# A change to a kernel

A Trainium2 kernel in raw Bass. Each change is traced through the code before it is run; then its result is given, and at the end why.

## The inputs

From the reference program:

~~~python
kernel_name = 'mk_vit_tower_d2_tok_img512_r4_c2bea9'
~~~

The reference program's inputs, by name, type and shape:

~~~text
x: float32 [32, 3, 96, 96]
L0_tok_W_main: float32 [64, 768]
L0_tok_b_main: float32 [64]
L0_tok_W_sx: float32 [16, 768]
L0_tok_b_sx: float32 [16]
L0_tok_W_sy: float32 [16, 768]
L0_tok_b_sy: float32 [16]
L0_tok_ln_g: float32 [128]
L0_tok_ln_b: float32 [128]
L0_attn_Wq: float32 [128, 128]
L0_attn_Wk: float32 [128, 128]
L0_attn_Wv: float32 [128, 128]
L0_attn_Wo: float32 [128, 128]
L0_attn_W1: float32 [512, 128]
L0_attn_b1: float32 [512]
L0_attn_W2: float32 [128, 512]
L0_attn_b2: float32 [128]
L0_attn_g1: float32 [128]
L0_attn_be1: float32 [128]
L0_attn_g2: float32 [128]
L0_attn_be2: float32 [128]
L0_ffn_W1: float32 [128, 128]
L0_ffn_b1: float32 [128]
L0_ffn_W2: float32 [128, 128]
L0_ffn_b2: float32 [128]
L1_attn_K1_w: float32 [128, 128]
L1_attn_K1_b: float32 [128]
L1_attn_Q1_w: float32 [128, 128]
L1_attn_K2_w: float32 [128, 128]
L1_attn_K2_b: float32 [128]
L1_attn_Q2_w: float32 [128, 128]
L1_attn_V_w: float32 [128, 128]
L1_attn_lambda_q1: float32 [8, 1]
L1_attn_lambda_k1: float32 [8, 1]
L1_attn_lambda_q2: float32 [8, 1]
L1_attn_lambda_k2: float32 [8, 1]
L1_attn_gn_w: float32 [128]
L1_attn_gn_b: float32 [128]
L1_attn_out_w: float32 [128, 128]
L1_attn_out_b: float32 [128]
L1_ffn_ln1_g: float32 [128]
L1_ffn_ln1_b: float32 [128]
L1_ffn_wq: float32 [128, 128]
L1_ffn_wk: float32 [128, 128]
L1_ffn_wv: float32 [128, 128]
L1_ffn_wo: float32 [128, 128]
L1_ffn_ln2_g: float32 [128]
L1_ffn_ln2_b: float32 [128]
L1_ffn_wr: float32 [128, 64]
L1_ffn_w1: float32 [64, 128, 512]
L1_ffn_b1: float32 [64, 512]
L1_ffn_w2: float32 [64, 512, 128]
L1_ffn_b2: float32 [64, 128]
~~~

## The kernel

This version passes the check below. Parts that the changes do not touch are left out, as marked.

~~~python
from contextlib import ExitStack
import numpy as np
import concourse.bass as bass
from concourse import mybir
ALU = mybir.AluOpType
ACT = mybir.ActivationFunctionType
F32 = mybir.dt.float32
BF16 = mybir.dt.bfloat16
U32 = mybir.dt.uint32
AX_X = mybir.AxisListType.X
D = 128
H = 8
HD = D // H
QUADS = 4
IMG = 32
CH, PX, GRID = 3, 16, 6
SEQ = GRID * GRID
T = IMG * SEQ
NB = 4
IB = IMG // NB
TB = T // NB
TP = 96
TPB = TB // TP
NT = T // TP
PAIRS = IB // 2
HALF = 64
SROWS = HALF + SEQ
F0 = 512
FC = F0 // D
E, FF = 64, 512
# ... lines 31 to 39 stand in the diff
NOWHERE = 1.0e6
GSIZE = D // 4 * SEQ
# ... lines 42 to 48 stand in the diff
BLOCKS = {}
_at = 0
for _name, _n in (("tok", 6), ("L0_attn_Wq", 1), ("L0_attn_Wq_rot", 1), ("L0_attn_Wk", 1), ("L0_attn_Wk_rot", 1),
                  ("L0_attn_Wv", 1), ("L0_attn_Wo", 1), ("L0_attn_W1", FC), ("L0_attn_W2", FC),
# ... lines 53 to 64 left out
def constants():
    c = np.zeros((D, CONST_COLS), np.float32)
    def put(name, value):
        a, n = CONST[name]
        value = np.asarray(value, np.float32)
        c[:value.shape[0], a:a + n] = value
# ... lines 71 to 81 left out
    put("parity", np.stack([(f // HD) % 2 == 0, (f // HD) % 2 == 1], 1))
    half = HD // 2
    inv = (np.float32(1.0) / np.float32(10000.0) ** (np.arange(0, HD, 2, dtype=np.float32) / np.float32(HD)))
    angle = (np.arange(SEQ, dtype=np.float32)[:, None] * inv.astype(np.float32)[None, :]).astype(np.float32)
    d = f % HD
# ... lines 87 to 99 stand in the diff
    put = {"const": constants()}
    x = ins["x"].reshape(NB, IB, CH, GRID, PX, GRID, PX).transpose(2, 4, 6, 0, 1, 3, 5)
    put["patches"] = x.reshape(6, D, NB, TB).transpose(1, 2, 0, 3)
    hp = PX // 2
# ... lines 104 to 119 left out
    bias = np.stack([np.stack([ins["L0_tok_b_sx" if q < 2 else "L0_tok_b_sy"], ins["L0_tok_b_main"][PX * q:PX * q + PX]])
# ... lines 121 to 130 left out
ORDER_FOUND = """
# ... lines 132 to 148 left out
    dif_sums2:2 gn_sum:1 moe_turn:0 dif_mix:2 gn_center:1 dif_v:3 gn_var:1 gn_rstd:1 gn_apply:1 dif_scores:3
    dif_out:1 moe_norm_a:1 dif_flip:2 moe_norm_b:1 dif_scores2:3 dif_pv:2 moe_qk:0 dif_sums:3 moe_turn:1 gn_sum:2
    dif_sums2:3 gn_center:2 moe_qk:1 dif_mix:3 moe_v:0 dif_flip:3 gn_var:2 gn_rstd:2 gn_apply:2 moe_scores:0
    dif_pv:3 dif_out:2 moe_v:1 gn_sum:3 moe_norm_a:2 moe_sums:0 gn_center:3 moe_norm_b:2 moe_scores:1 dif_base:3
# ... lines 153 to 162 stand in the diff
JOBS = {"tok_z": 1, "tok_shift": 1, "tok_turn": 1,
        "src_turn": 1, "rope_qk": 4, "rope_v": 2, "rope_flip": PAIRS, "rope_pv": 1, "rope_out": 1,
# ... lines 165 to 199 stand in the diff
    out_count_stages = ("rope_out", "net_out", "mix_out", "dif_out", "moe_out")
    def counts(names):
        found = {}
        for stage, b in ORDER:
# ... lines 204 to 206 left out
    normed_count = {(s.split("_")[0], b): n for (s, b), n in counts([p + "_norm_b" for p in normed_parts]).items()}
# ... lines 208 to 215 left out
    with ctx:
        def sb(name, shape, dt=F32):
            return ctx.enter_context(nc.sbuf_tensor(name, shape, dt))
        def sem(name):
            return ctx.enter_context(nc.semaphore(name))
        SC = PAIRS * 2 * SEQ
        scores = ctx.enter_context(nc.psum_tensor("scores", [D, QUADS, 512], F32))
        banks = [ctx.enter_context(nc.psum_tensor(f"bank{i}", [D, 512], F32)) for i in range(4)]
        bank_full = [sem(f"bank{i}_full") for i in range(4)]
        ring = sb("ring", [D, RING, 1024])
        cst = sb("cst", [D, CONST_COLS])
        def const(name, rows=D):
            a, n = CONST[name]
            return cst[0:rows, a:a + n]
        work = sb("work", [D, WORK])
        class Share:
            def __init__(self):
                self.at = 0
            def take(self, shape, dt=F32):
                n = int(np.prod(shape))
                a = work[:, self.at:self.at + n]
                self.at += n
                assert self.at <= WORK, self.at
                names = "abcdef"[:len(shape)]
                return a.rearrange(f"p ({' '.join(names)}) -> p {' '.join(names)}", **dict(zip(names, shape)))
# ... lines 241 to 249 left out
        second.at = max(second.at, first.at)
        qT = second.take([2, 2, TB])
        kT = second.take([2, TB])
        rot_a = second.take([2, TB])
        rot_b = second.take([2, TB])
# ... lines 255 to 265 stand in the diff
        rows = sb("rows", [TP, len(ROWS), D])
        cols = sb("cols", [D, NCOLS])
        tok_bias = cols[:, NCOLS - 1:NCOLS]
        net_bias = cols[:, len(COLS):len(COLS) + FC]
# ... lines 270 to 273 left out
        b1T = sb("b1T", [D, FC, E])
        b2nat = sb("b2nat", [E, D])
        h = sb("h", [TP, NT, D])
        src = sb("src", [TP, NT, D])
        mid = sb("mid", [TP, NT, D])
        norm = sb("norm", [TP, NT, D])
# ... lines 280 to 294 left out
        gate = sb("gate", [TP, NT, 4])
        oh = sb("oh", [TP, NT, 2, E])
        oh_both = sb("oh_both", [TP, NT, E], BF16)
        run = sb("run", [TP, NB + 1, E], BF16)
        before16 = sb("before16", [TP, TP], BF16)
        ones16 = sb("ones16", [TP, TP], BF16)
        cum = sb("cum", [TP, TPB, 2, E])
# ... lines 302 to 335 stand in the diff
        def fill(pe, job):
            n = job_number[job]
            if n >= 4:
                name, count = taken(jobs[n - 4])
                pe.wait_ge(S[name], count)
            return banks[n % 4]
        def filled(job):
            return bank_full[job_number[job] % 4]
        def read(eng, job):
            n = job_number[job]
            eng.wait_ge(bank_full[n % 4], n // 4 + 1)
            return banks[n % 4]
        def taken(job):
            stage, b, i = job
            part = stage.split("_")[0]
            at = {"rope": 0, "dif": 1, "moe": 2}.get(part, 0) * NB + b
            if stage.endswith("_turn") and part in turned_parts:
                return "x_turned", turned_count[part, b]
            if stage in ("rope_v", "dif_v", "moe_v"):
                return "v_ready", 4 * at + 2 * i + 2
            if stage in ("rope_flip", "dif_flip", "moe_flip"):
                return "pT_ready", PAIRS * at + i + 1
            if stage in ("rope_pv", "dif_pv", "moe_pv"):
                return "ctx_ready", at + 1
            if stage in out_count_stages:
                return "out_added", out_count[stage, b]
            return {
                "tok_z": ("z_biased", b + 1), "tok_shift": ("tok_added", b + 1), "tok_turn": ("tok_back", b + 1),
                "rope_qk": ("rot_parts", 4 * b + i + 1),
                "net_in": ("hid_ready", FC * b + i + 1), "mix_in": ("hid_ready", FC * NB + b + 1),
                "dif_qk": ("k_ready", 2 * NB + 4 * b + i + 1) if i % 2 else ("q_ready", NB + 2 * b + i // 2 + 1),
# ... lines 367 to 375 stand in the diff
                self.eng, self.s, self.n = eng, s, 0
            def step(self, ins):
                ins.then_inc(self.s, 1)
                self.n += 1
            def link(self, ins):
                self.step(ins)
                self.eng.wait_ge(self.s, self.n)
            def settle(self):
                self.eng.wait_ge(self.s, self.n)
        def block_of(name, i=0):
            return wT[:, BLOCKS[name][0] + i, :]
        def row(name):
            return rows[:, ROWS.index(name), :].unsqueeze(1).broadcast_to([TP, TPB, D])
# ... lines 389 to 391 left out
        def tiles(t, b):
            return t[:, TPB * b:TPB * b + TPB, :]
# ... lines 394 to 401 left out
        def _(sp):
            sp.dma_start(cst[:, :], ins["const"]).then_inc(S["const_in"], 16)
            sp.dma_start(wT[:, 0:6, :], ins["weights"][:, 0:6, :]).then_inc(S["patch_weights_in"], 16)
            sp.dma_start(cols[:, :], ins["cols"]).then_inc(S["patch_weights_in"], 16)
            for b in range(NB):
                sp.dma_start(patchT[:, b, :, :], ins["patches"][:, b, :, :]).then_inc(x_in[b], 16)
                if b == 1:
                    sp.dma_start(rows[:, :, :], ins["rows"].partition_broadcast(TP).rearrange("p (n c) -> p n c", c=D)).then_inc(S["rows_in"], 16)
                if b == 2:
                    sp.dma_start(wT[:, 6:NBLOCKS, :], ins["weights"][:, 6:NBLOCKS, :]).then_inc(S["weights_in"], 16)
            sp.dma_start(lambdas[:, :, :], ins["lambdas"].partition_broadcast(SROWS).rearrange("p (n h) -> p n h", h=H)
                         ).then_inc(S["lambdas_in"], 16)
# ... lines 414 to 427 stand in the diff
            for b in range(NB):
                sp.wait_ge(S["final_ready"], b + 1)
                sp.dma_start(out.rearrange("i s c -> (i s) c").rearrange("(n p) c -> p n c", p=TP)[:, TPB * b:TPB * b + TPB, :],
                             tiles(res, b)).then_inc(S["stored"], 16)
            sp.wait_ge(S["stored"], 16 * NB)
        @block.gpsimd
# ... lines 434 to 439 stand in the diff
            pool.memset(vd[:, :, :, :], 0.0).then_inc(S["v_pads"], 1)
            pool.wait_ge(S["const_in"], 16)
            pool.tensor_copy(before16[:, :], const("before", TP)).then_inc(S["before_made"], 1)
            pool.wait_ge(S["before_made"], 1)
# ... lines 444 to 448 left out
            def rsqrt(b, twice=False):
# ... lines 450 to 460 left out
                if not twice:
                    pool.tensor_tensor(n, n, r, ALU.mult).then_inc(S["rstd_ready"], 1)
# ... lines 463 to 469 left out
            for stage, b in ORDER:
# ... lines 471 to 486 left out
                if stage == "tok_norm_a" and b == NB - 1:
                    pool.wait_ge(S["z_biased"], NB)
                    pool.memset(probs[:, :, :, :, :, SEQ:HALF], 0.0).then_inc(S["probs_pads"], 1)
                if stage == "tok_norm_b":
                    pool.wait_ge(S["normed"], normed_count["tok", b])
# ... lines 492 to 494 left out
                    pool.tensor_tensor(tiles(h, b), tiles(h, b), row("L0_tok_ln_b"), ALU.add).then_inc(S["h_norm"], 1)
                if stage == "x2_norm_b":
                    pool.wait_ge(S["normed"], normed_count["x2", b])
                    st.link(pool.tensor_tensor(tiles(norm, b), tiles(norm, b), row("L0_attn_g2"), ALU.mult))
                    pool.tensor_tensor(tiles(norm, b), tiles(norm, b), row("L0_attn_be2"), ALU.add).then_inc(S["x2_ready"], 1)
                if stage in ("mix_base", "dif_base"):
                    pool.wait_ge(S["var"], var_of[name + "_norm_a", b])
                    pool.tensor_tensor(tiles(mid, b), tiles(h, b), row("L0_ffn_b2" if stage[0] == "m" else "L1_attn_out_b"), ALU.add
                                       ).then_inc(S["base_ready"], 1)
                if stage == "rt_gate":
                    pool.wait_ge(S["picked"], b + 1)
                    pool.wait_ge(S["run_ready"], b + 1)
                    g = TPB * b
                    st.link(pool.tensor_tensor(run[:, b + 1, :], run[:, b, :], oh_both[:, g, :], ALU.add))
                    for i in range(1, TPB):
                        last = pool.tensor_tensor(run[:, b + 1, :], run[:, b + 1, :], oh_both[:, g + i, :], ALU.add)
                        if i < TPB - 1:
# ... lines 512 to 526 stand in the diff
                if stage == "rt_store":
                    pool.wait_ge(S["out_added"], out_count["moe_out", b])
                    pool.tensor_tensor(tiles(h, b), tiles(h, b), tiles(src, b), ALU.add).then_inc(S["h_summed"], 1)
                if stage == "rope_qk":
                    pool.wait_ge(S["rot_parts"], 4 * b + 2)
                    pool.tensor_tensor(qT[:, b % 2, 0, :], rot_a[:, 0, :], rot_b[:, 0, :], ALU.add).then_inc(S["q_ready"], 1)
                    pool.wait_ge(S["rot_parts"], 4 * b + 4)
                    pool.tensor_tensor(kT[:, b % 2, :], rot_a[:, 1, :], rot_b[:, 1, :], ALU.add).then_inc(S["k_full"], 1)
                if stage in ("rope_sums", "moe_sums", "dif_sums", "dif_sums2"):
# ... lines 536 to 538 left out
                    if stage[:3] != "dif" and flips >= 2:
                        pool.wait_ge(S["pT_ready"], PAIRS * (flips - 1))
# ... lines 541 to 556 left out
                if stage == "x1_affine":
                    if b == 0:
                        pool.wait_ge(S["zero_in"], 32)
                    pool.wait_ge(S["normed"], normed_count["x1", b])
# ... lines 561 to 591 stand in the diff
                return nc.tensor.matmul(o, a, b, start=start, stop=stop)
            def turn(stage, b):
                job = (stage, b, 0)
                o = fill(pe, job)
                source = src if stage == "src_turn" else norm
                pe.wait_ge(S["normed"], normed_count[stage.split("_")[0], b])
                for i in range(TPB):
                    last = nc.tensor.transpose(o[:, TP * i:TP * i + TP], source[:, TPB * b + i, :], const("ident")[0:TP, 0:TP])
                last.then_inc(filled(job), 1)
            def features(job, w, b, n=None):
                o = fill(pe, job)
                x = x_of(job[0], b) if job[0] in ("net_in", "mix_in") else xTp[:, b % 2, 0:IB, 0:SEQ]
                mm(o[:, 0:TB], w, x).then_inc(filled(job), 1)
            def tokens(job, lhs, rhs_list, width=D):
# ... lines 606 to 609 left out
                last.then_inc(filled(job), 1)
            def values(stage, b, w):
                for half in range(2):
                    job = (stage, b, half)
                    o = fill(pe, job)
                    for i in range(IB // 2):
                        at = IB // 2 * half + i
# ... lines 617 to 658 left out
            for stage, b in ORDER:
# ... lines 660 to 751 left out
                elif stage == "moe_scores":
                    pe.wait_ge(S["q_ready"], 3 * NB + b + 1)
                    pe.wait_ge(S["k_ready"], 6 * NB + 2 * (b + 1))
                    score(score_n, b, 0)
                    score_n += 1
                elif stage == "rt_logits":
# ... lines 758 to 760 left out
                    pe.wait_ge(S["x_turned"], turned_count["rt", b])
                    tokens((stage, b, 0), lambda k, i: x_of(stage, b)[:, TP * i:TP * i + TP], [wr[:, :]], width=E)
                elif stage == "rt_count":
                    pe.wait_ge(S["picked"], b + 1)
                    pe.wait_ge(S["run_ready"], b + 1)
                    job = (stage, b, 0)
                    o = fill(pe, job)
                    for i in range(TPB):
                        to = o[0:TP, E * i:E * i + E]
                        mm(to, before16[:, :], oh_both[:, TPB * b + i, :], start=True, stop=False)
                        for j in range(i):
# ... lines 772 to 819 stand in the diff
                return nc.scalar.activation(o, i, f, **kw)
            flip_n = 0
            soft_n = 0
            v_n = 0
            for stage, b in ORDER:
                name = stage.split("_")[0]
                tok = slice(TB * b, TB * b + TB)
                if stage == "rope_v" and b == NB - 1:
                    act.wait_ge(S["lam_ready"], 1)
                    go(lambdas[:, 0:2, :], lambdas[:, 0:2, :], ACT.Exp).then_inc(S["lam_ready"], 1)
                if stage == "tok_z":
# ... lines 831 to 834 left out
                    go(zraw[:, tok], o[:, 0:TB]).then_inc(S["z_raw"], 1)
                    go(tokT[:, tok], o[:, 0:TB], ACT.Identity, bias=tok_bias[:, 0:1]).then_inc(S["z_biased"], 1)
                elif stage == "tok_turn":
                    o = read(act, (stage, b, 0))
                    go(tiles(h, b), o[0:TP, 0:TPB * D].rearrange("p (n c) -> p n c", c=D)).then_inc(S["tok_back"], 1)
# ... lines 840 to 873 left out
                elif stage in ("rope_v", "dif_v", "moe_v"):
                    if v_n == 0:
                        act.wait_ge(S["v_pads"], 1)
                    for half in range(2):
# ... lines 878 to 880 left out
                        for a in range(2):
# ... lines 882 to 885 left out
                            ins_ = go(v5[:, i0 + a:i0 + a + n], o5[:, 0:n])
                            if a and half:
                                ins_ = go(v5[:, 0], o5[:, n])
                            ins_.then_inc(S["v_ready"], 1)
                            v_n += 1
                elif stage in ("dif_qk", "moe_qk"):
                    if stage == "dif_qk" and b == 0:
                        act.wait_ge(S["mask_ready"], 4)
                    for j in range(JOBS[stage]):
# ... lines 895 to 897 left out
                        if j % 2 == 0:
                            ins_ = go(qT[:, b % 2, s, :], o[:, 0:TB])
                            ins_.then_inc(S["q_ready"], 1)
                        else:
                            for a in range(2):
                                if stage == "dif_qk":
                                    ins_ = go(kM[:, b % 2, s, a, :], o[:, 0:TB], ACT.Identity, scale=const("parity")[:, a:a + 1],
                                              bias=masked_bias[:, s, a:a + 1])
                                else:
                                    ins_ = go(kM[:, b % 2, s, a, :], o[:, 0:TB], ACT.Identity, scale=const("parity")[:, a:a + 1])
# ... lines 908 to 913 left out
                elif stage in ("rope_flip", "dif_flip", "moe_flip"):
                    for p in range(PAIRS):
# ... lines 916 to 918 left out
                        go(pT[:, flip_n % 2, :, p, :, :], both).then_inc(S["pT_ready"], 1)
                    flip_n += 1
                elif stage in ("rope_pv", "dif_pv", "moe_pv"):
                    o = read(act, (stage, b, 0))
                    go(ctxT[:, tok], o[:, 0:TB]).then_inc(S["ctx_ready"], 1)
                elif stage == "gn_center":
                    act.wait_ge(S["gn_centred"], b + 1)
                    go(gn_q[:, b % 2, :], ctxT[:, tok], ACT.Square).then_inc(S["square_ready"], 1)
                elif stage == "gn_apply":
                    act.wait_ge(S["gn_scaled"], b + 1)
                    go(ctxT[:, tok], ctxT[:, tok], ACT.Identity, bias=col("L1_attn_gn_b")).then_inc(S["square_ready"], 1)
                elif stage == "net_in":
                    for m in range(0, FC):
                        job = (stage, b, m)
                        o = read(act, job)
                        go(hid[:, m, b % 2, :], o[:, 0:TB], ACT.Relu, bias=net_bias[:, m:m + 1]).then_inc(S["hid_ready"], 1)
                elif stage == "mix_in":
                    job = (stage, b, 0)
                    o = read(act, job)
                    go(hid[:, 0, b % 2, :], o[:, 0:TB], ACT.Gelu, bias=col("L0_ffn_b1")).then_inc(S["hid_ready"], 1)
                elif stage == "rt_logits":
                    o = read(act, (stage, b, 0))
                    go(tiles(lg, b), o[0:TP, 0:TPB * E].rearrange("p (n e) -> p n e", e=E)).then_inc(S["logits_back"], 1)
                elif stage == "rt_gate":
# ... lines 943 to 962 stand in the diff
            st = Steps(dve, S["dve_step"])
            v.memset(scores[:, :, :], 0.0).then_inc(S["scores_zero"], 1)
            moments_n = 0
# ... lines 966 to 982 left out
            for stage, b in ORDER:
# ... lines 984 to 990 left out
                    v.tensor_tensor(lambdas[:, 1, :], lambdas[:, 2, :], lambdas[:, 3, :], ALU.mult).then_inc(S["lam_ready"], 1)
# ... lines 992 to 1097 left out
                    v.tensor_scalar(gn_s[:, 1, im], o[:, 0:IB], 1.0 / GSIZE, None, ALU.mult).then_inc(S["gn_mean_back"], 1)
# ... lines 1099 to 1105 left out
                elif stage == "gn_rstd":
                    o = read(dve, ("gn_var", b, 0))
                    v.tensor_scalar(gn_s[:, 3, im], o[:, 0:IB], 1.0 / GSIZE, None, ALU.mult).then_inc(S["gn_back"], 1)
# ... lines 1109 to 1113 left out
                elif stage == "rt_logits":
# ... lines 1115 to 1118 left out
                    v.tensor_tensor(gate[:, t, 3], top[:, t, 1], top[:, t, 0], ALU.subtract).then_inc(S["logits_ready"], 1)
# ... lines 1120 to 1123 left out
                    st.link(v.tensor_tensor(oh[:, t, :, :], const("iota_e", TP).unsqueeze(1).unsqueeze(1).broadcast_to([TP, TPB, 2, E]),
                                            top_f[:, t, :].unsqueeze(3).broadcast_to([TP, TPB, 2, E]), ALU.is_equal))
                    v.tensor_tensor(oh_both[:, t, :], oh[:, t, 0, :], oh[:, t, 1, :], ALU.add).then_inc(S["picked"], 1)
                elif stage == "rt_gate":
                    dve.wait_ge(S["gate_exp"], b + 1)
                    st.link(v.tensor_scalar(gate[:, t, 3], gate[:, t, 2], 1.0, None, ALU.add))
# ... lines 1130 to 1135 stand in the diff
                    st.link(v.tensor_tensor(cum[:, :, :, :], cnt, oh[:, t, :, :], ALU.mult))
                    v.tensor_reduce(pos[:, t, :], cum[:, :, :, :], AX_X, ALU.add).then_inc(S["placed"], 1)
                    dve.wait_ge(S["placed"], b + 1)
# ... lines 1139 to 1192 stand in the diff
                v.tensor_tensor(res[:, t, :], res[:, t, :], y[:, :, D:2 * D], ALU.add).then_inc(S["final_ready"], 1)
def kernel(**inputs):
    import numpy as _np
# ... lines 1196 to 1208 left out
~~~

## The check

Each version is built for the chip and then run in the instruction-level simulator with its race detector on. The run must end, and the outputs must be finite and agree with the reference within bounds. A version can fail by a data race, a semaphore race, a deadlock, NaN or inf, wrong values, a read of memory that it has not written, or a refusal by the build. The simulator fills memory that was never written with NaN and refuses most reads of bytes that still belong to an earlier tile.

## Change 1, to the kernel above

~~~diff
--- before.py
+++ after.py
@@ -31,9 +31,12 @@
 CAP = 2 * (T * 2 // E)
 SLOTS = E * CAP
 ST = SLOTS // D
-WIN = 96
+XW = 132
 RING = 11
-NG = 6
+CHUNKS = (2, 6, 8, 8, 8, 8, 8, 8, 8)
+NX = 4
+NY = 8
+LAG = 2
 WORK = 17088
 EPS = 1e-5
 BEYOND = 8192.0
@@ -42,7 +45,7 @@
 CONST = {}
 _at = 0
 for _name, _n in (("ident", D), ("swap", D), ("order", D), ("group", D), ("parity", 2), ("cos", SEQ), ("sin", SEQ),
-                  ("iota_e", E), ("iota_lo", D), ("iota_hi", ST), ("before", TP), ("ids", 2 * NT)):
+                  ("iota_e", E), ("before", TP), ("ids", 2 * NT)):
     CONST[_name] = (_at, _n)
     _at += _n
 CONST_COLS = _at
@@ -87,13 +90,11 @@
     put("cos", np.cos(angle)[:, d % half].T)
     put("sin", (np.sin(angle)[:, d % half] * np.where(d < half, -1.0, 1.0)).T)
     put("iota_e", np.tile(np.arange(E), (D, 1)))
-    put("iota_lo", np.tile(np.arange(D), (D, 1)))
-    put("iota_hi", np.tile(np.arange(ST), (D, 1)))
     t = np.arange(TP)
     put("before", t[:, None] < t[None, :])
     ids = np.zeros((TP, NT, 2))
     for k in range(2):
-        ids[:, :, k] = 2 * (np.arange(NT)[None, :] * TP + t[:, None]) + k + 1
+        ids[:, :, k] = 2 * (np.arange(NT)[None, :] * TP + t[:, None]) + k
     put("ids", ids.reshape(TP, -1))
     return c
 def packed(ins):
@@ -153,10 +154,10 @@
     moe_flip:0 gn_var:3 gn_rstd:3 moe_sums:1 moe_pv:0 gn_apply:3 moe_out:0 moe_turn:2 rt_norm_a:0 rt_norm_b:0
     dif_out:3 moe_norm_a:3 moe_flip:1 moe_qk:2 rt_turn:0 moe_pv:1 rt_store:0 moe_norm_b:3 moe_v:2 moe_out:1
     moe_turn:3 rt_norm_a:1 rt_logits:0 rt_gate:0 moe_qk:3 rt_norm_b:1 rt_store:1 moe_scores:2 rt_count:0 rt_gm:0
-    rt_turn:1 moe_v:3 moe_sums:2 moe_scores:3 rt_map:0 moe_flip:2 moe_sums:3 rt_logits:1 rt_gate:1 moe_pv:2
+    rt_turn:1 moe_v:3 moe_sums:2 moe_scores:3 moe_flip:2 moe_sums:3 rt_logits:1 rt_gate:1 moe_pv:2
     moe_out:2 moe_flip:3 rt_norm_a:2 rt_count:1 rt_norm_b:2 moe_pv:3 moe_out:3 rt_gm:1 rt_norm_a:3 rt_turn:2
-    rt_logits:2 rt_store:2 rt_map:1 rt_gate:2 rt_count:2 rt_norm_b:3 rt_turn:3 rt_gm:2 rt_logits:3 rt_gate:3
-    rt_map:2 rt_count:3 rt_gm:3 rt_map:3 rt_store:3
+    rt_logits:2 rt_store:2 rt_gate:2 rt_count:2 rt_norm_b:3 rt_turn:3 rt_gm:2 rt_logits:3 rt_gate:3
+    rt_count:3 rt_gm:3 rt_store:3
 """
 def plan():
     return [tuple((w.split(":")[0], int(w.split(":")[1]))) for w in ORDER_FOUND.split()]
@@ -165,35 +166,17 @@
         "x1_turn": 1, "net_in": FC, "net_out": 1, "mix_turn": 1, "mix_in": 1, "mix_out": 1,
         "dif_turn": 1, "dif_qk": 4, "dif_v": 2, "dif_flip": PAIRS, "dif_pv": 1, "gn_sum": 1, "gn_var": 1, "dif_out": 1,
         "moe_turn": 1, "moe_qk": 2, "moe_v": 2, "moe_flip": PAIRS, "moe_pv": 1, "moe_out": 1,
-        "rt_turn": 1, "rt_logits": 1, "rt_count": 1, "rt_map": 1}
+        "rt_turn": 1, "rt_logits": 1, "rt_count": 1}
 def build(nc, ins, out):
     ORDER = plan()
     job_number = {}
     for stage, b in ORDER:
         for i in range(JOBS.get(stage, 0)):
             job_number[stage, b, i] = len(job_number)
-    moe_order = []
-    turned = 0
-    returned = 0
-    for b in range(NB + 1):
-        moe_order += [("bias_turn", b)] * (b < NB) + [("bias", b - 1)] * (b > 0)
-    for e in range(E + 1):
-        if e < E:
-            need = min(ST, (min(e + 3, E - 1) * CAP + WIN - 1) // D + 1)
-            while turned < need:
-                moe_order.append(("take", turned))
-                turned += 1
-            moe_order.append(("hidden", e))
-        if e >= 1:
-            moe_order.append(("expert", e - 1))
-            while (returned + 1) * D <= (e - 1) * CAP:
-                moe_order.append(("give", returned))
-                returned += 1
-    while returned < ST:
-        moe_order.append(("give", returned))
-        returned += 1
-    for kind, i in moe_order:
-        job_number[kind, i, 0] = len(job_number)
+    chunk_of = [c for c, n in enumerate(CHUNKS) for _ in range(n)]
+    chunk_at = [sum(CHUNKS[:c]) for c in range(len(CHUNKS) + 1)]
+    assert len(chunk_of) == E
+    soft_total = sum(s in ("rope_scores", "dif_scores", "dif_scores2", "moe_scores") for s, _ in ORDER)
     jobs = list(job_number)
     turned_parts = ("src", "x1", "mix", "dif", "moe", "rt")
     normed_parts = ("tok", "x2") + turned_parts
@@ -255,11 +238,10 @@
         kM = second.take([2, 2, 2, TB])
         vd = second.take([2, IB, D])
         third = Share()
-        xe = third.take([SLOTS + WIN])
-        yT = third.take([SLOTS])
-        hT = third.take([3, FC, WIN])
-        got = third.take([NG, D])
-        ys = third.take([4, D])
+        xrows = third.take([E, XW])
+        xe = third.take([NX, CAP])
+        hT = third.take([NX, FC, CAP])
+        ys = third.take([NY, D])
         gmT = third.take([NB, TB])[0:E]
         wT = sb("wT", [D, NBLOCKS, D])
         wr = sb("wr", [D, E])
@@ -302,34 +284,29 @@
         pos = sb("pos", [TP, NT, 2])
         flat = sb("flat", [TP, NT, 2])
         far = sb("far", [TP, NT, 2])
-        flat_u = sb("flat_u", [TP, 3, NT, 2], U32)
-        flat_f = sb("flat_f", [TP, 2, NT, 2])
+        flat_u = sb("flat_u", [TP, NT, 2], U32)
         kept = sb("kept", [TP, NT, 2])
         kept_gate = sb("kept_gate", [TP, NT, 2])
-        lo1 = sb("lo1", [TP, TPB, 2, D])
-        hi1 = sb("hi1", [TP, TPB, 2, ST])
-        pay = sb("pay", [TP, TPB, 2, 2 * ST])
+        xrow = sb("xrow", [TP, 2, TPB, 2, XW])
+        blank = sb("blank", [D, XW])
         gm = sb("gm", [TP, NT, E])
-        smap = sb("smap", [D, 2 * ST])
-        smap2 = sb("smap2", [D, 2, ST])
-        put_u = sb("put_u", [D, ST], U32)
-        get_u = sb("get_u", [D, 2, ST], U32)
-        x2d = nc.dram_tensor("x2_rows", [T, D], F32, kind="Internal").ap()
+        put_u = sb("put_u", [CAP, E], U32)
+        xslot = nc.dram_tensor("slot_rows", [SLOTS, XW], F32, kind="Internal").ap()
         ytok = nc.dram_tensor("expert_rows", [2 * T, D], F32, kind="Internal").ap()
         names = """const_in patch_weights_in rows_in weights_in lambdas_in late_in zero_in tok_back v_pads probs_pads scores_zero
             tri_made before_made z_raw z_biased tok_added h_norm var rstd_ready
             normed x_turned rot_parts q_ready k_full k_ready v_ready s_full exp_in exp_done sums_ready
             probs_ready map_scaled ctx_ready gn_stat gn_back gn_ready out_added affine_ready hid_ready
-            mask_ready x2_stored logits_ready picked mapped map_added run_ready hi_ready paid split map_ready xe_ready h_full yT_ready ys_ready
-            x2_ready base_ready h_summed src_ready stored gm_ready gmT_ready bias_added lam_ready square_ready pT_ready gn_mean_back gn_centred
+            mask_ready logits_ready picked run_ready slot_ready gate_in blank_made blank_sent slots_sent put_ready xe_ready h_in h_full y_full ys_ready
+            x2_ready base_ready h_summed src_ready stored gm_ready gm_turned gmT_ready bias_full bias_added lam_ready square_ready pT_ready gn_mean_back gn_centred
             gn_scaled half_scaled logits_back placed gate_exp dve_step pool_step final_ready
            """.split()
         S = {n: sem(n) for n in names}
         back_in = [sem(f"back_in{b}") for b in range(NB)]
         x_in = [sem(f"x_in{b}") for b in range(NB)]
         w_here = [sem(f"expert_here{i}") for i in range(RING)]
-        got_here = [sem(f"got{i}") for i in range(NG)]
-        ys_gone = [sem(f"ys_gone{i}") for i in range(4)]
+        rows_here = [sem(f"rows_here{i}") for i in range(len(CHUNKS))]
+        ys_gone = [sem(f"ys_gone{i}") for i in range(NY)]
         def bank(job):
             n = job_number[job]
             return banks[n % 4]
@@ -367,9 +344,6 @@
                 "moe_qk": ("k_ready", 6 * NB + 2 * b + 2) if i % 2 else ("q_ready", 3 * NB + b + 1),
                 "gn_sum": ("gn_mean_back", b + 1), "gn_var": ("gn_back", b + 1),
                 "rt_logits": ("logits_back", b + 1), "rt_count": ("placed", b + 1),
-                "rt_map": ("map_added", b + 1),
-                "take": ("xe_ready", b + 1), "hidden": ("h_full", b + 1), "expert": ("yT_ready", b + 1),
-                "give": ("ys_ready", b + 1), "bias_turn": ("gmT_ready", b + 1), "bias": ("bias_added", b + 1),
             }[stage]
         class Steps:
             def __init__(self, eng, s):
@@ -414,14 +388,22 @@
             sp.dma_start(wr[:, :], ins["router"]).then_inc(S["late_in"], 16)
             sp.dma_start(b1T[:, :, :], ins["b1"]).then_inc(S["late_in"], 16)
             sp.dma_start(b2nat[:, :], ins["b2"]).then_inc(S["late_in"], 16)
-            for e in range(E):
+            for e in range(RING):
+                sp.dma_start(ring[:, e, :], ins["experts"][e]).then_inc(w_here[e], 16)
+            sp.wait_ge(S["blank_made"], 1)
+            sp.dma_start(xslot.rearrange("(p n) c -> p n c", p=D), blank[:, :].unsqueeze(1).broadcast_to([D, ST, XW])
+                         ).then_inc(S["blank_sent"], 16)
+            sp.wait_ge(S["slots_sent"], 16 * 2 * NT)
+            for c in range(len(CHUNKS)):
+                at = slice(chunk_at[c], chunk_at[c + 1])
+                sp.dma_start(xrows[0:CAP, at, :], xslot.rearrange("(e s) c -> s e c", s=CAP)[:, at, :]).then_inc(rows_here[c], 16)
+            for e in range(RING, E):
                 s = e % RING
-                if e >= RING:
-                    sp.wait_ge(S["yT_ready"], e - RING + 1)
+                sp.wait_ge(S["ys_ready"], e - RING + 1)
                 sp.dma_start(ring[:, s, :], ins["experts"][e]).then_inc(w_here[s], 16)
-            sp.wait_ge(S["yT_ready"], E)
-            for i in range(4):
-                sp.wait_ge(ys_gone[i], 16 * (ST // 4))
+            sp.wait_ge(S["ys_ready"], E)
+            for i in range(NY):
+                sp.wait_ge(ys_gone[i], 16 * (E // NY))
             for b in range(NB):
                 sp.dma_start(back_of(b), ytok.rearrange("(n p k) c -> p n (k c)", p=TP, k=2)[:, TPB * b:TPB * b + TPB, :]
                              ).then_inc(back_in[b], 16)
@@ -434,6 +416,8 @@
         def _(pool):
             st = Steps(pool, S["pool_step"])
             st.step(pool.memset(minus_half[:, :], -0.5))
+            st.link(pool.memset(blank[:, :], 0.0))
+            pool.memset(blank[:, D:D + 1], NOWHERE).then_inc(S["blank_made"], 1)
             st.step(pool.memset(xTp[:, :, :, :], 0.0))
             pool.memset(run[:, 0, :], 0.0).then_inc(S["run_ready"], 1)
             st.step(pool.memset(ones16[:, :], 1.0))
@@ -512,15 +496,26 @@
                             st.link(last)
                     last.then_inc(S["run_ready"], 1)
                 if stage == "rt_count":
+                    pool.wait_ge(S["normed"], normed_count["rt", b])
                     t = slice(TPB * b, TPB * b + TPB)
-                    pool.wait_ge(S["hi_ready"], b + 1)
-                    ids = const("ids", TP).rearrange("p (n k) -> p n k", k=2)[:, t, :].unsqueeze(3).broadcast_to([TP, TPB, 2, ST])
-                    st.step(pool.tensor_tensor(pay[:, :, :, 0:ST], hi1[:, :, :, :], ids, ALU.mult))
-                    pool.tensor_tensor(pay[:, :, :, ST:2 * ST], hi1[:, :, :, :], gate[:, t, 0:2].unsqueeze(3).broadcast_to([TP, TPB, 2, ST]),
-                                       ALU.mult).then_inc(S["paid"], 1)
+                    st.link(pool.tensor_tensor(tiles(mid, b), tiles(norm, b), row("L1_ffn_ln2_g"), ALU.mult))
+                    if b >= 2:
+                        pool.wait_ge(S["slots_sent"], 16 * 2 * TPB * (b - 1))
+                    st.step(pool.tensor_copy(xrow[:, b % 2, :, :, D], const("ids", TP).rearrange("p (n k) -> p n k", k=2)[:, t, :]))
+                    st.link(pool.tensor_tensor(xrow[:, b % 2, :, :, 0:D], tiles(mid, b).unsqueeze(2).broadcast_to([TP, TPB, 2, D]),
+                                               row("L1_ffn_ln2_b").unsqueeze(2).broadcast_to([TP, TPB, 2, D]), ALU.add))
+                    if b == 0:
+                        pool.wait_ge(S["blank_sent"], 16)
+                    pool.wait_ge(S["gate_in"], b + 1)
+                    pool.wait_ge(S["slot_ready"], b + 1)
+                    for n in range(TPB):
+                        for k in range(2):
+                            pool.indirect_dma_start(out=xslot[:, :], out_offset=bass.IndirectOffsetOnAxis(ap=flat_u[:, TPB * b + n, k:k + 1], axis=0),
+                                                    in_=xrow[:, b % 2, n, k, :], in_offset=None, bounds_check=SLOTS - 1, oob_is_err=False
+                                                    ).then_inc(S["slots_sent"], 16)
                 if stage == "rt_gm":
                     t = slice(TPB * b, TPB * b + TPB)
-                    pool.wait_ge(S["hi_ready"], b + 1)
+                    pool.wait_ge(S["slot_ready"], b + 1)
                     st.link(pool.tensor_tensor(kept_gate[:, t, :], gate[:, t, 0:2], kept[:, t, :], ALU.mult))
                     st.link(pool.tensor_tensor(oh[:, t, :, :], oh[:, t, :, :], kept_gate[:, t, :].unsqueeze(3).broadcast_to([TP, TPB, 2, E]), ALU.mult))
                     pool.tensor_tensor(gm[:, t, :], oh[:, t, 0, :], oh[:, t, 1, :], ALU.add).then_inc(S["gm_ready"], 1)
@@ -561,31 +556,12 @@
                     st.link(pool.tensor_tensor(tiles(mid, b), tiles(norm, b), row("L0_attn_g1"), ALU.mult))
                     st.link(pool.tensor_tensor(tiles(mid, b), tiles(mid, b), row("L0_attn_be1"), ALU.add))
                     pool.tensor_tensor(tiles(mid, b), tiles(mid, b), row("L0_attn_b2"), ALU.add).then_inc(S["affine_ready"], 1)
-                if stage == "rt_store":
-                    pool.wait_ge(S["normed"], normed_count["rt", b])
-                    st.link(pool.tensor_tensor(tiles(mid, b), tiles(norm, b), row("L1_ffn_ln2_g"), ALU.mult))
-                    st.link(pool.tensor_tensor(tiles(mid, b), tiles(mid, b), row("L1_ffn_ln2_b"), ALU.add))
-                    pool.dma_start(x2d.rearrange("(n p) c -> p n c", p=TP)[:, TPB * b:TPB * b + TPB, :], tiles(mid, b)
-                                   ).then_inc(S["x2_stored"], 16)
-            pool.wait_ge(S["map_ready"], 1)
-            pool.wait_ge(S["x2_stored"], 16 * NB)
-            gathered = 0
-            def gather(i):
-                if i >= NG:
-                    pool.wait_ge(S["xe_ready"], i - NG + 1)
-                pool.indirect_dma_start(out=got[:, i % NG, :], out_offset=None, in_=x2d[:, :],
-                                        in_offset=bass.IndirectOffsetOnAxis(ap=get_u[:, 1, i:i + 1], axis=0)
-                                        ).then_inc(got_here[i % NG], 16)
-            for kind, i in moe_order:
-                if kind == "take":
-                    while gathered < min(ST, i + 3):
-                        gather(gathered)
-                        gathered += 1
-                if kind == "give":
-                    pool.wait_ge(S["ys_ready"], i + 1)
-                    pool.indirect_dma_start(out=ytok[:, :], out_offset=bass.IndirectOffsetOnAxis(ap=put_u[:, i:i + 1], axis=0),
-                                            in_=ys[:, i % 4, :], in_offset=None, bounds_check=2 * T - 1, oob_is_err=False
-                                            ).then_inc(ys_gone[i % 4], 16)
+            for e in range(E):
+                pool.wait_ge(S["put_ready"], chunk_of[e] + 1)
+                pool.wait_ge(S["ys_ready"], e + 1)
+                pool.indirect_dma_start(out=ytok[:, :], out_offset=bass.IndirectOffsetOnAxis(ap=put_u[:, e:e + 1], axis=0),
+                                        in_=ys[0:CAP, e % NY, :], in_offset=None, bounds_check=2 * T - 1, oob_is_err=False
+                                        ).then_inc(ys_gone[e % NY], 16)
         @block.tensor
         def _(pe):
             def mm(o, a, b, start=True, stop=True):
@@ -772,48 +748,66 @@
                             mm(to, ones16[:, :], oh_both[:, TPB * b + j, :], start=False, stop=False)
                         last = mm(to, ones16[:, :], run[:, b, :], start=False, stop=True)
                     last.then_inc(filled(job), 1)
-                elif stage == "rt_map":
-                    pe.wait_ge(S["mapped"], b + 1)
-                    pe.wait_ge(S["paid"], b + 1)
-                    job = (stage, b, 0)
-                    o = fill(pe, job)
-                    for i in range(TPB):
-                        for k in range(2):
-                            last = mm(o[:, 0:2 * ST], lo1[:, i, k, :], pay[:, i, k, :],
-                                      start=(i == 0 and k == 0), stop=(i == TPB - 1 and k == 1))
-                    last.then_inc(filled(job), 1)
-            for kind, i in moe_order:
-                job = (kind, i, 0)
-                o = fill(pe, job)
-                if kind == "take":
-                    pe.wait_ge(got_here[i % NG], 16 * (i // NG + 1))
-                    nc.tensor.transpose(o[:, 0:D], got[:, i % NG, :], const("ident")).then_inc(filled(job), 1)
-                elif kind == "hidden":
-                    e, s = i, i % RING
-                    pe.wait_ge(S["xe_ready"], min(ST, (e * CAP + WIN - 1) // D + 1))
-                    pe.wait_ge(w_here[s], 16 * (e // RING + 1))
-                    for c in range(FC):
-                        last = mm(o[:, WIN * c:WIN * c + WIN], ring[:, s, D * c:D * c + D], xe[:, CAP * e:CAP * e + WIN])
-                    last.then_inc(filled(job), 1)
-                elif kind == "expert":
-                    e, s = i, i % RING
-                    pe.wait_ge(S["h_full"], e + 1)
-                    for c in range(FC):
-                        last = mm(o[:, 0:WIN], ring[:, s, FF + D * c:FF + D * c + D], hT[:, e % 3, c, :], start=(c == 0), stop=(c == FC - 1))
-                    last.then_inc(filled(job), 1)
-                elif kind == "give":
-                    pe.wait_ge(S["yT_ready"], min(E, -(-(i + 1) * D // CAP)))
-                    nc.tensor.transpose(o[:, 0:D], yT[:, D * i:D * i + D], const("ident")).then_inc(filled(job), 1)
-                elif kind == "bias_turn":
-                    pe.wait_ge(S["gm_ready"], NB)
-                    for t in range(TPB):
-                        last = nc.tensor.transpose(o[0:E, TP * t:TP * t + TP], gm[:, TPB * i + t, :], const("ident")[0:TP, 0:TP])
-                    last.then_inc(filled(job), 1)
-                elif kind == "bias":
-                    pe.wait_ge(S["gmT_ready"], i + 1)
-                    for t in range(TPB):
-                        last = mm(o[0:TP, D * t:D * t + D], gmT[:, i, TP * t:TP * t + TP], b2nat[:, :])
-                    last.then_inc(filled(job), 1)
+            def bias_turn(b):
+                pe.wait_ge(S["gm_ready"], b + 1)
+                if b >= 1:
+                    pe.wait_ge(S["gmT_ready"], b)
+                for i in range(TPB):
+                    last = nc.tensor.transpose(scores[0:E, 3, TP * i:TP * i + TP], gm[:, TPB * b + i, :], const("ident")[0:TP, 0:TP])
+                last.then_inc(S["gm_turned"], 1)
+            def bias(b, o):
+                pe.wait_ge(S["gmT_ready"], b + 1)
+                for i in range(TPB):
+                    last = mm(o[0:TP, D * i:D * i + D], gmT[:, b, TP * i:TP * i + TP], b2nat[:, :])
+                last.then_inc(S["bias_full"], 1)
+            def x_turn(e):
+                pe.wait_ge(rows_here[chunk_of[e]], 16)
+                if e >= 2:
+                    pe.wait_ge(S["xe_ready"], e - 1)
+                nc.tensor.transpose(banks[2 + e % 2][:, 0:CAP], xrows[0:CAP, e, 0:D], const("ident")[0:CAP, 0:CAP]
+                                    ).then_inc(bank_full[2 + e % 2], 1)
+            pe.wait_ge(S["exp_in"], soft_total)
+            for b in range(4):
+                jobs_left = [n for n in range(len(jobs)) if n % 4 == b]
+                name, count = taken(jobs[jobs_left[-1]])
+                pe.wait_ge(S[name], count)
+            bias_turn(0)
+            bias_turn(1)
+            bias(0, banks[0])
+            bias_turn(2)
+            bias(1, banks[1])
+            pe.wait_ge(S["bias_added"], 1)
+            bias(2, banks[0])
+            x_turn(0)
+            x_turn(1)
+            for e in range(E + LAG):
+                if e + 2 < E:
+                    x_turn(e + 2)
+                f = e - LAG
+                if e < E:
+                    pe.wait_ge(S["xe_ready"], e + 1)
+                    pe.wait_ge(w_here[e % RING], 16 * (e // RING + 1))
+                    if e >= 3:
+                        pe.wait_ge(S["h_full"], e - 2)
+                if f >= 0:
+                    pe.wait_ge(S["h_full"], f + 1)
+                    pe.wait_ge(S["bias_added"], min(f + 2, 3))
+                    if f >= 2:
+                        pe.wait_ge(S["ys_ready"], f - 1)
+                for c in range(FC):
+                    if e < E:
+                        last = mm(scores[:, e % 3, CAP * c:CAP * c + CAP], ring[:, e % RING, D * c:D * c + D], xe[:, e % NX, :])
+                        if c == FC - 1:
+                            last.then_inc(S["h_in"], 1)
+                    if f >= 0:
+                        last = mm(banks[f % 2][0:CAP, 0:D], hT[:, f % NX, c, :], ring[:, f % RING, FF + D * c:FF + D * c + D],
+                                  start=(c == 0), stop=(c == FC - 1))
+                        if c == FC - 1:
+                            last.then_inc(S["y_full"], 1)
+                if e == 0:
+                    bias_turn(3)
+                if e == 1:
+                    bias(3, scores[:, 3, :])
         @block.scalar
         def _(act):
             def go(o, i, f=ACT.Copy, **kw):
@@ -943,20 +937,13 @@
                     act.wait_ge(S["logits_ready"], b + 1)
                     t = slice(TPB * b, TPB * b + TPB)
                     go(gate[:, t, 2], gate[:, t, 3], ACT.Exp).then_inc(S["gate_exp"], 1)
-            for kind, i in moe_order:
-                job = (kind, i, 0)
-                if kind == "hidden":
-                    if i >= 3:
-                        act.wait_ge(S["yT_ready"], i - 2)
-                    o = read(act, job)
-                    for c in range(FC):
-                        ins_ = go(hT[:, i % 3, c, 0:CAP], o[:, WIN * c:WIN * c + CAP], ACT.Gelu_apprx_tanh, bias=b1T[:, c, i:i + 1])
-                    ins_.then_inc(S["h_full"], 1)
-                elif kind == "give":
-                    if i >= 4:
-                        act.wait_ge(ys_gone[i % 4], 16 * (i // 4))
-                    o = read(act, job)
-                    go(ys[:, i % 4, :], o[:, 0:D], ACT.Identity, scale=smap[:, ST + i:ST + i + 1]).then_inc(S["ys_ready"], 1)
+            for e in range(E):
+                if e >= NX:
+                    act.wait_ge(S["y_full"], e - NX + 1)
+                act.wait_ge(S["h_in"], e + 1)
+                for c in range(FC):
+                    ins_ = go(hT[:, e % NX, c, :], scores[:, e % 3, CAP * c:CAP * c + CAP], ACT.Gelu_apprx_tanh, bias=b1T[:, c, e:e + 1])
+                ins_.then_inc(S["h_full"], 1)
         @block.vector
         def _(dve):
             v = nc.vector
@@ -1130,6 +1117,9 @@
                     st.step(v.tensor_scalar(flat[:, t, :], top_f[:, t, :], float(CAP), None, ALU.mult))
                     st.link(v.reciprocal(gate[:, t, 0], gate[:, t, 3]))
                     st.link(v.tensor_tensor(gate[:, t, 1], gate[:, t, 2], gate[:, t, 0], ALU.mult))
+                    if b >= 2:
+                        dve.wait_ge(S["slots_sent"], 16 * 2 * TPB * (b - 1))
+                    v.tensor_copy(xrow[:, b % 2, :, :, D + 1], gate[:, t, 0:2]).then_inc(S["gate_in"], 1)
                 elif stage == "rt_count":
                     o = read(dve, (stage, b, 0))
                     cnt = o[0:TP, 0:TPB * E].rearrange("p (n e) -> p n e", e=E).unsqueeze(2).broadcast_to([TP, TPB, 2, E])
@@ -1139,54 +1129,51 @@
                     st.step(v.tensor_scalar(far[:, t, :], pos[:, t, :], float(CAP), BEYOND, ALU.is_ge, ALU.mult))
                     st.step(v.tensor_scalar(kept[:, t, :], pos[:, t, :], float(CAP), None, ALU.is_lt))
                     st.link(v.tensor_tensor(flat[:, t, :], flat[:, t, :], pos[:, t, :], ALU.add))
-                    st.link(v.tensor_tensor(flat_u[:, 0, t, :], flat[:, t, :], far[:, t, :], ALU.add))
-                    st.step(v.tensor_scalar(flat_u[:, 1, t, :], flat_u[:, 0, t, :], 127, None, ALU.bitwise_and))
-                    st.link(v.tensor_scalar(flat_u[:, 2, t, :], flat_u[:, 0, t, :], 7, None, ALU.logical_shift_right))
-                    v.tensor_copy(flat_f[:, :, t, :], flat_u[:, 1:3, t, :]).then_inc(S["split"], 1)
-                    dve.wait_ge(S["split"], b + 1)
-                    if b >= 1:
-                        dve.wait_ge(S["map_added"], b)
-                    v.tensor_tensor(hi1[:, :, :, :], const("iota_hi", TP).unsqueeze(1).unsqueeze(1).broadcast_to([TP, TPB, 2, ST]),
-                                    flat_f[:, 1, t, :].unsqueeze(3).broadcast_to([TP, TPB, 2, ST]), ALU.is_equal).then_inc(S["hi_ready"], 1)
-                    v.tensor_tensor(lo1[:, :, :, :], const("iota_lo", TP).unsqueeze(1).unsqueeze(1).broadcast_to([TP, TPB, 2, D]),
-                                    flat_f[:, 0, t, :].unsqueeze(3).broadcast_to([TP, TPB, 2, D]), ALU.is_equal).then_inc(S["mapped"], 1)
-                elif stage == "rt_map":
-                    o = read(dve, (stage, b, 0))
-                    if b == 0:
-                        last = v.tensor_copy(smap[:, :], o[:, 0:2 * ST])
-                    else:
-                        last = v.tensor_tensor(smap[:, :], smap[:, :], o[:, 0:2 * ST], ALU.add)
-                    last.then_inc(S["map_added"], 1)
-            dve.wait_ge(S["map_added"], NB)
-            st.step(v.memset(xe[:, SLOTS:SLOTS + WIN], 0.0))
-            st.step(v.memset(hT[:, :, :, CAP:WIN], 0.0))
-            st.settle()
-            st.step(v.tensor_scalar(smap2[:, 0, :], smap[:, 0:ST], 0.0, NOWHERE, ALU.is_equal, ALU.mult))
-            st.step(v.tensor_scalar(get_u[:, 0, :], smap[:, 0:ST], 1.0, 1.0, ALU.max, ALU.subtract))
-            st.settle()
-            st.step(v.tensor_tensor(smap2[:, 1, :], smap2[:, 0, :], smap[:, 0:ST], ALU.add))
-            st.step(v.tensor_scalar(get_u[:, 1, :], get_u[:, 0, :], 1, None, ALU.logical_shift_right))
-            st.settle()
-            v.tensor_scalar(put_u[:, :], smap2[:, 1, :], 1.0, None, ALU.subtract).then_inc(S["map_ready"], 1)
-            for kind, i in moe_order:
-                job = (kind, i, 0)
-                if kind == "take":
-                    o = read(dve, job)
-                    v.tensor_copy(xe[:, D * i:D * i + D], o[:, 0:D]).then_inc(S["xe_ready"], 1)
-                elif kind == "expert":
-                    o = read(dve, job)
-                    v.tensor_copy(yT[:, CAP * i:CAP * i + CAP], o[:, 0:CAP]).then_inc(S["yT_ready"], 1)
-                elif kind == "bias_turn":
-                    o = read(dve, job)
-                    v.tensor_copy(gmT[:, i, :], o[0:E, 0:TB]).then_inc(S["gmT_ready"], 1)
-                elif kind == "bias":
-                    dve.wait_ge(S["h_summed"], NB)
-                    o = read(dve, job)
-                    t = slice(TPB * i, TPB * i + TPB)
-                    v.tensor_tensor(h[:, t, :], o[0:TP, 0:TPB * D].rearrange("p (n c) -> p n c", c=D), h[:, t, :], ALU.add
-                                    ).then_inc(S["bias_added"], 1)
+                    v.tensor_tensor(flat_u[:, t, :], flat[:, t, :], far[:, t, :], ALU.add).then_inc(S["slot_ready"], 1)
+            def bias_in(b):
+                dve.wait_ge(S["gm_turned"], b + 1)
+                v.tensor_copy(gmT[:, b, :], scores[0:E, 3, 0:TB]).then_inc(S["gmT_ready"], 1)
+            def bias_add(b, o):
+                t = slice(TPB * b, TPB * b + TPB)
+                dve.wait_ge(S["h_summed"], b + 1)
+                dve.wait_ge(S["bias_full"], b + 1)
+                v.tensor_tensor(h[:, t, :], o[0:TP, 0:TPB * D].rearrange("p (n c) -> p n c", c=D), h[:, t, :], ALU.add
+                                ).then_inc(S["bias_added"], 1)
+            def x_in_place(e):
+                if e >= NX:
+                    dve.wait_ge(S["h_in"], e - NX + 1)
+                i = 2 + e % 2
+                dve.wait_ge(bank_full[i], len([n for n in range(len(jobs)) if n % 4 == i]) + e // 2 + 1)
+                v.tensor_copy(xe[:, e % NX, :], banks[i][:, 0:CAP]).then_inc(S["xe_ready"], 1)
+            bias_in(0)
+            bias_in(1)
+            bias_add(0, banks[0])
+            bias_in(2)
+            bias_add(1, banks[1])
+            bias_add(2, banks[0])
+            x_in_place(0)
+            x_in_place(1)
+            for e in range(E + LAG):
+                if e + 2 < E:
+                    x_in_place(e + 2)
+                if e < E and e == chunk_at[chunk_of[e]]:
+                    at = slice(e, chunk_at[chunk_of[e] + 1])
+                    dve.wait_ge(rows_here[chunk_of[e]], 16)
+                    v.tensor_copy(put_u[:, at], xrows[0:CAP, at, D]).then_inc(S["put_ready"], 1)
+                f = e - LAG
+                if f >= 0:
+                    if f >= NY:
+                        dve.wait_ge(ys_gone[f % NY], 16 * (f // NY))
+                    dve.wait_ge(S["y_full"], f + 1)
+                    v.tensor_scalar(ys[0:CAP, f % NY, :], banks[f % 2][0:CAP, 0:D], xrows[0:CAP, f, D + 1:D + 2], None, ALU.mult
+                                    ).then_inc(S["ys_ready"], 1)
+                if e == 0:
+                    bias_in(3)
+                if e == 1:
+                    bias_add(3, scores[:, 3, :])
             for b in range(NB):
                 t = slice(TPB * b, TPB * b + TPB)
+                dve.wait_ge(S["bias_added"], b + 1)
                 dve.wait_ge(back_in[b], 16)
                 y = back_of(b)
                 st.link(v.tensor_tensor(res[:, t, :], h[:, t, :], y[:, :, 0:D], ALU.add))
~~~

### Trace

1. The hunks in order.
- Constants: `WIN` and `NG` go; `XW = 132`, `CHUNKS`, `NX`, `NY`, `LAG` come; the `iota_lo`/`iota_hi` columns go; `ids` loses its `+ 1`.
- `ORDER_FOUND`, `JOBS`, `build`: the `rt_map` stages and `moe_order` go; `chunk_of`, `chunk_at`, `soft_total` come.
- `third`: `xrows`, `xe`, `hT`, `ys`, `gmT` over `work`.
- Buffers and semaphores: `xrow`, `blank`, `put_u`, DRAM `xslot`; `slots_sent`, `gate_in`, `slot_ready`, `rows_here` and others.
- `taken`: the tail stages go.
- sync: the blank store, chunk loads, ring refills.
- gpsimd: blank memsets; scatters in `rt_count`; a scatter per expert to `ytok`.
- tensor, scalar, vector: a hand-pipelined expert loop on `scores` and `banks`; `gate_in` and `slot_ready`.

2. Sizes. `CAP` = 72, `SLOTS` = 4608, `ST` = 36; `CHUNKS` sums to 64. `third` takes 8448 + 288 + 1152 + 1024 + 1152 = 12064 of 17088 columns. New named tensors: `xrow` 6336 B, `blank` 528, `put_u` 256, together 7120 B per partition. Freed: 7056 B of tensors and 656 B of constants. The total shrinks.

3. PSUM. Hidden outputs take 4 * 72 = 288 columns of `scores[:, e % 3]`, the gate transposes 288 of bank 3, the biases 384. Each fits 512. The second matmul has lhsT `hT` [128, 72] and rhs [128, 128], so 72 output partitions. Interleaved accumulation groups sit in different banks, so neither `start` clears the other's bits.

4. Does the tail enter banks still in use? PE waits on `taken` of the last job of each bank and on `exp_in` >= `soft_total` = 16. The lines that increment `exp_in` are left out. `bank_full` for `x_turn` counts the prior jobs plus `e // 2 + 1`, matching one increment per transpose.

5. Is bank 0 free at f = 0? `min(f + 2, 3)` gives only 2, while `bias(2, banks[0])` is read by the third bias add. That wait alone is too small. At e = 2, however, PE also waits `xe_ready` >= 3, and on VectorE those copies follow `bias_add(2, banks[0])`; the Trainium skill's PSUM page calls that queue strict FIFO, and the last of several instructions carries the count. Bank 0 is closed by `pe.wait_ge(S["xe_ready"], e + 1)`.

6. Expert loop, e = 0, 1, 2, 30, 65. `x_turn(2)` at e = 0 needs `xe_ready` 1, from `x_in_place(0)`. `bias_turn(3)` after e = 0 needs `gmT_ready` 3; `bias(3)` at e = 1 needs 4, given by `bias_in(3)` at VectorE's e = 0. At e = 30, PE needs `h_full` 28, so `scores[:, 0]` from expert 27 is read; f = 28 needs `ys_ready` 27, freeing bank 0 from expert 26. `xe` slot reuse waits `h_in`; `hT` waits `y_full`; `ys` waits its own `ys_gone[f % 8]`; the ring waits `ys_ready`. At e = 65, f = 63 ends the loop. No cycle appears.

7. Indices. An empty slot holds `NOWHERE` and gate 0 from `blank`; 1e6 exceeds `2 * T - 1`, so its scatter is skipped. A used slot carries `2 * token + k`, which matches `(n p k)` in the final load. Slots at 8192 and above are past `SLOTS - 1` and skipped.

8. Is the blank store ordered before the scatters? Pool waits `blank_sent` 16 at b = 0 and the later batches follow on the same issuing queue. `xrows` loads wait 16 * 24 = 384, the full total of `slots_sent`, so every scatter has landed.

9. Is all of `xrow` written? Columns 0:128 and 128 come from Pool, 129 from VectorE. `XW` is 132, so 130 and 131 have no writer, and `in_=xrow[:, b % 2, n, k, :]` moves them. They hold the simulator's NaN fill, which such a copy, if it is not refused, would carry into `xslot` and then `xrows`. Consumers use only `0:D`, `D` and `D + 1`, so no result depends on them. Whether a copy of such bytes is itself refused is not settled by the lines; the risk stands as an uninitialised read.

10. `slots_sent` in the middle. Each batch issues six scatters, each `.then_inc(S["slots_sent"], 16)`. For b = 2 VectorE waits `16 * 2 * TPB * (b - 1)` = 96 before writing `xrow[:, 0, ..., D + 1]`, and Pool waits 96 before rewriting columns 0 to 128. The 96 is meant as "batch 0 done". Can batch 1 supply part of it? Batch 1 on Pool waits `normed`, `gate_in` 2 and `slot_ready` 2; its `slots_sent` wait is under `if b >= 2`. None follows batch 0's scatters landing, so up to twelve transfers are in flight on one semaphore.

11. Does the queue order them? The Trainium skill's DMA page says up to 16 engines finish independently and add 1 each, that an intermediate count does not say which transfer landed, and that two in-flight DMAs sharing a semaphore can satisfy the earlier one's threshold; it asks for one semaphore per in-flight slot. So 96 can be reached with increments of batch 1 while a batch 0 scatter is still reading `xrow[:, 0]`. At b = 3 the same holds for 192 with batch 2. Elsewhere the kernel splits these: `x_in[b]`, `back_in[b]`, `rows_here[c]`, `ys_gone[f % NY]`. Other semaphores with several transfers in flight at once, such as `stored`, are waited on at their total only.

12. Remaining places. `mid` is written in `rt_count` after `normed` of `rt`, so the moved affine keeps its wait. `put_u` is written per chunk after `rows_here` and read after `put_ready`. The final loop now waits `bias_added`. `blank`'s second memset follows a `link`.

13. Weighing. The loop, banks and sizes hold. Two faults remain: the two unwritten columns, met earlier but harmless to any value used, and the 96 and 192 waits on `slots_sent`, which different increments can meet on any schedule since nothing separates the batches. The forecast is a semaphore race on `slots_sent`, with the unwritten columns as the second candidate.

Verdict before the run: it fails with a semaphore race (chance of passing: 24 in 100).

### Result

The version read memory that it had not written, or went out of bounds.

~~~text
RuntimeError: Attempt to read data for sbuf tensor xrow (id: 49) accessed memory that's partially uninitialized
~~~

## Trying a fix

Step 9 holds: of `XW = 132` columns in `xrow`, 130 and 131 have no writer, yet each scatter reads the full row. With `XW = 130` every column has one. The patch also splits `slots_sent` per batch, curing the race of steps 10 and 11.

~~~diff
--- before.py
+++ after.py
@@ -32,5 +32,5 @@
 SLOTS = E * CAP
 ST = SLOTS // D
-XW = 132
+XW = 130
 RING = 11
 CHUNKS = (2, 6, 8, 8, 8, 8, 8, 8, 8)
@@ -298,5 +298,5 @@
             normed x_turned rot_parts q_ready k_full k_ready v_ready s_full exp_in exp_done sums_ready
             probs_ready map_scaled ctx_ready gn_stat gn_back gn_ready out_added affine_ready hid_ready
-            mask_ready logits_ready picked run_ready slot_ready gate_in blank_made blank_sent slots_sent put_ready xe_ready h_in h_full y_full ys_ready
+            mask_ready logits_ready picked run_ready slot_ready gate_in blank_made blank_sent put_ready xe_ready h_in h_full y_full ys_ready
             x2_ready base_ready h_summed src_ready stored gm_ready gm_turned gmT_ready bias_full bias_added lam_ready square_ready pT_ready gn_mean_back gn_centred
             gn_scaled half_scaled logits_back placed gate_exp dve_step pool_step final_ready
@@ -307,4 +307,5 @@
         w_here = [sem(f"expert_here{i}") for i in range(RING)]
         rows_here = [sem(f"rows_here{i}") for i in range(len(CHUNKS))]
+        slots_sent = [sem(f"slots_sent{b}") for b in range(NB)]
         ys_gone = [sem(f"ys_gone{i}") for i in range(NY)]
         def bank(job):
@@ -394,5 +395,6 @@
             sp.dma_start(xslot.rearrange("(p n) c -> p n c", p=D), blank[:, :].unsqueeze(1).broadcast_to([D, ST, XW])
                          ).then_inc(S["blank_sent"], 16)
-            sp.wait_ge(S["slots_sent"], 16 * 2 * NT)
+            for b in range(NB):
+                sp.wait_ge(slots_sent[b], 16 * 2 * TPB)
             for c in range(len(CHUNKS)):
                 at = slice(chunk_at[c], chunk_at[c + 1])
@@ -501,5 +503,5 @@
                     st.link(pool.tensor_tensor(tiles(mid, b), tiles(norm, b), row("L1_ffn_ln2_g"), ALU.mult))
                     if b >= 2:
-                        pool.wait_ge(S["slots_sent"], 16 * 2 * TPB * (b - 1))
+                        pool.wait_ge(slots_sent[b - 2], 16 * 2 * TPB)
                     st.step(pool.tensor_copy(xrow[:, b % 2, :, :, D], const("ids", TP).rearrange("p (n k) -> p n k", k=2)[:, t, :]))
                     st.link(pool.tensor_tensor(xrow[:, b % 2, :, :, 0:D], tiles(mid, b).unsqueeze(2).broadcast_to([TP, TPB, 2, D]),
@@ -513,5 +515,5 @@
                             pool.indirect_dma_start(out=xslot[:, :], out_offset=bass.IndirectOffsetOnAxis(ap=flat_u[:, TPB * b + n, k:k + 1], axis=0),
                                                     in_=xrow[:, b % 2, n, k, :], in_offset=None, bounds_check=SLOTS - 1, oob_is_err=False
-                                                    ).then_inc(S["slots_sent"], 16)
+                                                    ).then_inc(slots_sent[b], 16)
                 if stage == "rt_gm":
                     t = slice(TPB * b, TPB * b + TPB)
@@ -1119,5 +1121,5 @@
                     st.link(v.tensor_tensor(gate[:, t, 1], gate[:, t, 2], gate[:, t, 0], ALU.mult))
                     if b >= 2:
-                        dve.wait_ge(S["slots_sent"], 16 * 2 * TPB * (b - 1))
+                        dve.wait_ge(slots_sent[b - 2], 16 * 2 * TPB)
                     v.tensor_copy(xrow[:, b % 2, :, :, D + 1], gate[:, t, 0:2]).then_inc(S["gate_in"], 1)
                 elif stage == "rt_count":
~~~

Columns 0:128 and 128 come from Pool and 129 from VectorE, so the scatters read only written bytes. Each batch now has its own semaphore, waited on at its full 96. Space shrinks; three more semaphores are needed. The stores, loads and buffers follow `XW`. The expert loop has not yet run, so a fault hidden there, or in the reuse of `work` behind left-out lines, is the main risk. Chance of passing: 77 in 100.

The patched version passed the check.

The run confirms that no unwritten `xrow` byte is read and that the expert loop passes; it was not run on a chip. Both parts are cures: the scatter moves 130 written columns, and each 96 is one batch's total, which adds only the order that the shared 96 was meant to give. The shared `slots_sent` was never reported, and no run tested either half alone, so the race rests on the code. It gives up two pad columns and takes three more semaphores.

## Why change 1 failed

The rule is from the stated check: a DMA's read of SBUF bytes that the version has not written fails, whether or not a result depends on them. Before the change Pool stored `tiles(mid, b)`, whose 128 columns the affine had all written, so no pad existed.

For the shared count the rule is that an increment which a wait did not count is safe if it is ordered after the wait or after the increments the wait counted. Batch 1's increments are ordered after neither at the 96.

A chip would not be harmed by the pad, by the printed code: `x_turn` reads `0:D`, `put_u` reads `D`, the scaling reads `D + 1:D + 2`. The two columns would carry stray bytes that no one uses (not run).

The trace in hindsight. Step 9 found the place, then left it open: "Whether a copy of such bytes is itself refused is not settled by the lines". The stated check settles it. Step 13 repeated the slip by ranking the pad "harmless to any value used" below the semaphore, although the read occurs on every schedule and already at b = 0, before the first such wait at b = 2.

Steps 10 and 11 hold that batch 1 can help meet the 96. Nothing separates the batches, so mixing is possible, not certain. The failing run stopped on the pad and reported no race. In the patched version each batch increments `slots_sent[b]`, and the waits at `slots_sent[b - 2]` ask for that batch's whole total. The recounted sizes of step 2 (12064 columns, 7120 and 7056 bytes) hold.

To carry over. When a row is padded and a DMA reads the whole row, list the writer of every column; an unwritten pad column fails this check even if nothing uses it, and a fault met earlier in the run ranks above one met later.
